# A change to a kernel

A Trainium2 kernel in raw Bass. Each change is traced through the code before it is run; then its result is given, and at the end why.

## The inputs

From the reference program:

~~~python
kernel_name = 'mk_flamingo_gated_d4_seqx_r8_309f21'
~~~

The reference program's inputs, by name, type and shape:

~~~text
x: float32 [2, 512, 128]
ctx_1024: float32 [2, 77, 128]
mask_Bx1xSxS2_if1: int32 [2, 1, 512, 77]
g_xattn: float32 [4]
g_ffn: float32 [4]
L0_xattn_w_sim: float32 [384]
L0_xattn_b_sim: float32 [1]
L0_xattn_W_qv: float32 [512, 128]
L0_xattn_b_qv: float32 [128]
L0_ffn_w1_shared: float32 [128, 512]
L0_ffn_w2_shared: float32 [512, 128]
L0_ffn_w1_routed: float32 [8, 128, 512]
L0_ffn_w2_routed: float32 [8, 512, 128]
L0_ffn_w_router: float32 [128, 8]
L1_xattn_Wq: float32 [128, 1024]
L1_xattn_Wk: float32 [128, 1024]
L1_xattn_Wv: float32 [128, 1024]
L1_xattn_Wo: float32 [1024, 128]
L1_ffn_w1: float32 [512, 128]
L1_ffn_b1: float32 [512]
L1_ffn_w2: float32 [128, 512]
L1_ffn_b2: float32 [128]
L2_xattn_Wq: float32 [128, 128]
L2_xattn_Wk: float32 [128, 128]
L2_xattn_Wv: float32 [128, 128]
L2_xattn_Wo: float32 [128, 128]
L2_xattn_bo: float32 [128]
L2_ffn_w_gate: float32 [512, 128]
L2_ffn_w_up: float32 [512, 128]
L2_ffn_w_down: float32 [128, 512]
L3_xattn_Wq: float32 [128, 128]
L3_xattn_bq: float32 [128]
L3_xattn_Wk: float32 [128, 128]
L3_xattn_bk: float32 [128]
L3_xattn_Wv: float32 [128, 128]
L3_xattn_bv: float32 [128]
L3_ffn_Wr: float32 [128, 8]
L3_ffn_br: float32 [8]
L3_ffn_W1: float32 [8, 128, 512]
L3_ffn_b1: float32 [8, 512]
L3_ffn_W2: float32 [8, 512, 128]
L3_ffn_b2: float32 [8, 128]
~~~

## The kernel

This version passes the check below. Parts that the changes do not touch are left out, as marked.

~~~python
from contextlib import ExitStack
import numpy as np
import concourse.bass as bass
from concourse import mybir
ALU = mybir.AluOpType
ACT = mybir.ActivationFunctionType
F32 = mybir.dt.float32
BF16 = mybir.dt.bfloat16
F32R = mybir.dt.float32r
I32 = mybir.dt.int32
U32 = mybir.dt.uint32
AX = mybir.AxisListType.X
P = 128
B, SEQ, D = 2, 512, 128
TB = SEQ // P
T = B * TB
R = 77
E = 8
FF = 512
C = FF // P
H = 16
HR = H * R
CH = -(-HR // P)
HB = 512 // R
HEADS = [(h, min(h + HB, H)) for h in range(0, H, HB)]
DH1, DH2 = 64, D // H
NK1 = H * DH1 // P
# ... lines 28 to 35 stand in the diff
QD = D // 4
QCH = [list(range(q * QH * R // P, ((q + 1) * QH * R - 1) // P + 1)) for q in range(4)]
EPS = 1e-5
MAGIC = 1.5 * 2.0 ** 23
# ... lines 40 to 42 left out
class Ring:
    def __init__(self, banks, full, free, keys):
        self.banks, self.full_sems, self.free_sems = banks, full, free
        self.use = {k: (i % len(banks), i // len(banks)) for i, k in enumerate(keys)}
        assert len(self.use) == len(keys)
    def bank(self, key):
        return self.banks[self.use[key][0]]
    def full(self, key):
        return self.full_sems[self.use[key][0]]
    def free(self, key):
        return self.free_sems[self.use[key][0]]
# ... lines 54 to 57 left out
    def filled(self, key):
        return self.full(key), self.use[key][1] + 1
    def freed(self, key):
        return self.free(key), self.use[key][1] + 1
def bank_keys():
# ... lines 63 to 66 left out
    s += [("maxT", "bat"), ("all", "bat"), "cw1"]
    t += [("aT0", b) for b in range(B)]
    s += [("hq", b) for b in range(B)]
    s += [("hc", b) for b in range(B)]
# ... lines 71 to 92 stand in the diff
        for n in range(T):
            if layer == "L2x" and n < B:
                s.append(("q2", n))
# ... lines 96 to 121 left out
def program(nc, a, out):
    ctx = ExitStack()
    with ctx:
        def sb(name, shape, dt=F32):
            return ctx.enter_context(nc.sbuf_tensor(name, shape, dt))
        def sem(name):
            return ctx.enter_context(nc.semaphore(name))
# ... lines 129 to 139 left out
        experts = sb("experts", [P, E + 1, 2, FF])
        wqT1 = sb("wqT1", [P, H * DH1 // P, D])
        wkv1 = sb("wkv1", [P, 2, H * DH1])
        wo1 = sb("wo1", [P, H * DH1 // P, D])
# ... lines 144 to 155 left out
        ident = sb("ident", [P, P])
# ... lines 157 to 159 left out
        iotaj = sb("iotaj", [P, NB])
        before = sb("before", [P, P], BF16)
# ... lines 162 to 164 left out
        G = sb("G", [P, 8])
# ... lines 166 to 168 left out
        m1 = sb("m1", [P, B, HR])
        n1 = sb("n1", [P, B, CH, D])
        kv2T = sb("kv2T", [P, 2, B * R])
        k2blk = sb("k2blk", [P, B, H, R])
        v2 = sb("v2", [P, B, CH, D])
        k3T = sb("k3T", [P, B * R])
        m3 = sb("m3", [P, B * R])
        cb3 = sb("cb3_row", [1, B * R])
        v3 = sb("v3", [R, B, D])
# ... lines 178 to 189 left out
        ln = sb("ln", [P, T, D])
        lnT = sb("lnT", [P, T, P])
        lnTf = lnT[:, :, :].rearrange("p t n -> p (t n)")
        att_all = sb("att_all", [P, B * TB * (R + P)])
# ... lines 194 to 206 left out
        pw = sb("pw", [P, K2, T])
        oh = sb("oh", [P, K2, T, E])
        taken = sb("taken", [P, T, E], BF16)
        nblk = sb("nblk", [P, 4, E])
# ... lines 211 to 217 stand in the diff
        acc = sb("acc", [P, B, TB, D])
        pmax = sb("pmax", [P, 4, H])
# ... lines 220 to 233 left out
        pr = sb("pr", [P, 3, HR])
        prT = sb("prT", [P, 2, CH, P])
        kv1T = hT[:, :, :, :].rearrange("p n c k -> p (n c k)")[:, 0:2 * NK1 * B * R].rearrange(
# ... lines 237 to 247 left out
        w1s = prodT
        w2s = acc[:, :, :, :].rearrange("p b t d -> p b (t d)")
# ... lines 250 to 265 stand in the diff
               hq_prod[:, :, :, :].rearrange("p w b n -> p (w b n)")[:, 0:HR]]
        b2_flat = m1[:, :, :].rearrange("p b n -> p (b n)")[0:1, 0:E * D]
# ... lines 268 to 272 left out
            return Ring(part, [sem(f"{name}{i}_full") for i in range(len(part))],
                        [sem(f"{name}{i}_free") for i in range(len(part))], keys)
# ... lines 275 to 281 stand in the diff
        ld_sem = {n: sem("loaded_" + n) for n in DMAS}
        def loaded(name):
            return ld_sem[name], 16 * DMAS[name]
        const_ready = sem("const_ready")
        pool_step = sem("pool_step")
        dve_step = sem("dve_step")
# ... lines 288 to 304 stand in the diff
        ln_ready = sem("ln_ready")
        var_ready = sem("var_ready")
# ... lines 307 to 309 left out
        att_ready = sem("att_ready")
# ... lines 311 to 331 left out
        def ln_done(layer, b):
            return ln_ready, 2 * LAYERS.index(layer) + b + 1
# ... lines 334 to 344 left out
        def _(sp):
            def ld(name, dst, src):
                sp.dma_start(dst, src).then_inc(ld_sem[name], 16)
# ... lines 348 to 364 left out
            ld("shared", experts[:, E, 1, :], a["w2_s"])
            ld("l1f", fw1[:, :], a["fw1"])
            ld("l1f", fw2[:, :, :], a["fw2"])
            ld("l1f", fb1[:, :], a["fb1"])
# ... lines 369 to 377 stand in the diff
            def weights(j):
                if j >= NW:
                    sp.wait_ge(*O.filled(("dn", j - NW)))
# ... lines 381 to 396 stand in the diff
                sp.wait_ge(y_stored[i], 16 * len(range(i, NB, 4)))
            for b in range(B):
                for k in range(K2):
                    r = k * T * P + b * SEQ
                    sp.dma_start(gy[:, k, b * TB:b * TB + TB, :],
                                 yt[r:r + SEQ, :].rearrange("(t p) d -> p t d", p=P)).then_inc(y_back[b], 16)
            sp.wait_ge(*ln_done("L1x", B - 1))
            ld("l3f", experts[:, 0:E, 0, :], a["w1_3"])
            ld("l3f", experts[:, 0:E, 1, :], a["w2_3"])
            sp.wait_ge(*O.filled(("L1x", B - 1)))
            ld("l3f", b2_flat, a["b2_3"])
            outr = out.rearrange("b (t p) d -> p (b t) d", p=P)
            for b in range(B):
                sp.wait_ge(x_final, b + 1)
                sp.dma_start(outr[:, b * TB:b * TB + TB, :], x[:, b * TB:b * TB + TB, :]).then_inc(stored, 16)
            sp.wait_ge(stored, 16 * B)
        @block.gpsimd
        def _(pool):
            pool.dma_start(gates[:, 0:4], a["g_xattn"].partition_broadcast(P)).then_inc(ld_sem["gates"], 16)
            pool.dma_start(gates[:, 4:8], a["g_ffn"].partition_broadcast(P)).then_inc(ld_sem["gates"], 16)
            pool.memset(minus_half[:, :], -0.5).then_inc(pool_step, 1)
            pool.memset(ident[:, :], 0.0).then_inc(pool_step, 1)
            pool.memset(headmask[:, :], 1.0).then_inc(pool_step, 1)
            pool.memset(ones[:, :], 1.0)
# ... lines 421 to 429 stand in the diff
            pool.affine_select(out=headmask[:, :], in_=headmask[:, :], compare_op=ALU.is_ge, fill=0.0,
                               base=0, pattern=[[-DH2, H]], channel_multiplier=1).then_inc(pool_step, 1)
            pool.wait_ge(pool_step, 4)
            pool.affine_select(out=headmask[:, :], in_=headmask[:, :], compare_op=ALU.is_ge, fill=0.0,
                               base=DH2 - 1, pattern=[[DH2, H]], channel_multiplier=-1).then_inc(const_ready, 1)
            pool.wait_ge(const_ready, 2)
            pool.tensor_copy(identb[:, :], ident[:, :]).then_inc(const_ready, 1)
            pool.iota(iotaj[:, :], pattern=[[1, NB]], base=0, channel_multiplier=0,
                      allow_small_or_imprecise_dtypes=True).then_inc(const_ready, 1)
            pool.memset(onesb[:, :], 1.0).then_inc(pool_step, 1)
            pool.wait_ge(pool_step, 5)
            pool.affine_select(out=before[:, :], in_=onesb[:, :], compare_op=ALU.is_ge, fill=0.0,
                               base=-1, pattern=[[1, P]], channel_multiplier=-1).then_inc(const_ready, 1)
            def inverse_root(layer):
                for b in range(B):
                    pool.wait_ge(*var_done(layer, b))
# ... lines 446 to 456 stand in the diff
                pool.tensor_tensor(bias[:, :], bias[:, :], G[:, gate:gate + 1].to_broadcast([P, D]),
                                   ALU.mult).then_inc(biased, 1)
                pool.wait_ge(biased, first + 1)
                for b in range(B):
                    rows = x[:, b * TB:b * TB + TB, :]
                    pool.wait_ge(*ln_done(layer, b))
                    pool.tensor_tensor(rows, rows, bias[:, :].unsqueeze(1).to_broadcast([P, TB, D]),
                                       ALU.add).then_inc(biased, 1)
            def normalise(layer):
                for n in range(T):
                    pool.wait_ge(p_recip, T * (layer == "L2x") + n + 1)
                    v = pr4[n % 4].rearrange("p (h r) -> p h r", h=H)
                    pool.tensor_tensor(v, v, psums[:, n % 4, 1, :].unsqueeze(2).to_broadcast([P, H, R]),
                                       ALU.mult).then_inc(p_ready, 1)
# ... lines 471 to 488 stand in the diff
            inverse_root("L1f")
            pool.wait_ge(*loaded("l2x"))
# ... lines 491 to 496 left out
        def _(act):
            def copy_out(ring_, key, dst, src):
                act.wait_ge(*ring_.filled(key))
                act.activation(dst, src, ACT.Copy).then_inc(ring_.free(key), 1)
            def copy_chunks(key, dst, c0, c1):
                bank = TR.bank(key)
                act.wait_ge(*TR.filled(key))
                full = min(c1, HR // P)
                ins = act.activation(dst[:, c0:full, :],
                                     bank[:, 0:(full - c0) * P].rearrange("p (c k) -> p c k", k=P), ACT.Copy)
                if full < c1:
                    ins = act.activation(dst[0:HR - full * P, full, :],
                                         bank[0:HR - full * P, (full - c0) * P:(full - c0 + 1) * P], ACT.Copy)
                ins.then_inc(TR.free(key), 1)
# ... lines 511 to 519 left out
            act.activation(G[:, :], gates[:, :], ACT.Tanh).then_inc(gates_ready, 1)
# ... lines 521 to 537 left out
            copy_out(S, "cw1", cw1[:, :, :], S.bank("cw1")[0:R, 0:B * D].rearrange("r (b d) -> r b d", b=B))
            probabilities(1)
            act.wait_ge(*S.freed(("all", "bat")))
            for b in range(B):
# ... lines 542 to 590 stand in the diff
                    act.wait_ge(*S.filled(("bu", GRP[g - 2][1] - 1)))
# ... lines 592 to 607 stand in the diff
                def exps(n):
                    act.wait_ge(*S.freed((layer, n, len(HEADS) - 1)))
# ... lines 610 to 635 left out
            for b in range(B):
                for c in range(C):
                    key = ("h1", b, c)
                    act.wait_ge(*S.filled(key))
                    act.activation(hT[:, b, c, :], S.bank(key)[:, :], ACT.Gelu, bias=wsc[:, 4 + c:5 + c],
                                   scale=wsc[:, 2:3]).then_inc(S.free(key), 1)
# ... lines 642 to 685 left out
        def _(pe):
            def acquire(ring_, key):
                if ring_.reused(key):
                    pe.wait_ge(*ring_.freed_before(key))
                return ring_.bank(key)
            def transpose_rows(layer, b, rows=ln):
                key = ("lnT", layer, b)
                bank = acquire(TR, key)
                pe.wait_ge(*ln_done(layer, b))
                for t in range(TB):
                    ins = pe.transpose(bank[:, t * P:t * P + P], rows[:, b * TB + t, 0:D], ident[:, :])
                ins.then_inc(TR.full(key), 1)
# ... lines 698 to 706 left out
            def transpose_quantised(layer, b):
# ... lines 708 to 712 left out
                ins.then_inc(TR.full(key), 1)
            def transpose_chunks(key, src, c0, c1, id_):
                bank = acquire(TR, key)
                for c in range(c0, c1):
                    n = min(P, HR - c * P)
                    ins = pe.transpose(bank[0:n, (c - c0) * P:(c - c0 + 1) * P], src[:, c * P:c * P + n], id_[:, :])
                ins.then_inc(TR.full(key), 1)
# ... lines 720 to 751 left out
            idle_work(acquire(S, ("maxT", "bat")), 4)
            transpose_rows("L0x", 1)
            idle_work(acquire(S, ("maxT", "bat")), 2)
            scores_0(1)
# ... lines 756 to 770 stand in the diff
                for t in range(TB):
                    ins = pe.transpose(bank[0:R, t * P:t * P + P], att[:, b, t, :], ident[:, :])
                ins.then_inc(TR.full(("aT0", b)), 1)
# ... lines 774 to 777 left out
            spread("bat", bmax[:, 1:1 + B]).then_inc(S.full(("all", "bat")), 1)
# ... lines 779 to 783 left out
            for b in range(B):
                bank = acquire(S, ("hq", b))
                pe.wait_ge(*TR.freed(("aT0", b)))
# ... lines 787 to 809 left out
            def m3_and_v3():
                bank = acquire(S, "m3")
                pe.wait_ge(*S.freed("k3"))
                pe.matmul(bank[:, 0:B * R], w3x[:, 0, :], k3T[:, :], start=True, stop=True)
                pe.matmul(bank[0:1, B * R:2 * B * R], b3x[:, 0:1], k3T[:, :], start=True, stop=True).then_inc(S.full("m3"), 1)
                bank = acquire(S, "v3")
                for b in range(B):
                    pe.matmul(bank[0:R, b * D:b * D + D], ctxT[:, b, :], w3x[:, 2, :], start=True, stop=False)
                    ins = pe.matmul(bank[0:R, b * D:b * D + D], ones[0:1, 0:R], row_bv3[:, :], start=False, stop=True)
                ins.then_inc(S.full("v3"), 1)
            def router(b):
                bank = acquire(S, ("router", b))
                pe.wait_ge(*lnT_done("L0f", b))
                for t in range(TB):
                    ins = pe.matmul(bank[:, t * E:t * E + E], lnT[:, b * TB + t, :], w_router[:, :], start=True, stop=True)
                ins.then_inc(S.full(("router", b)), 1)
# ... lines 826 to 837 stand in the diff
            pe.matmul(bank[:, 0:T * E], before[:, :], takenf, start=True, stop=False)
            for i in range(1, T):
                pe.matmul(bank[:, i * E:T * E], onesb[:, :], takenf[:, 0:(T - i) * E], start=False, stop=i == T - 1)
            for t in range(T):
# ... lines 842 to 855 stand in the diff
            pe.matmul(bank[:, B * R:2 * B * R], w2x[:, 2, :], ctxTf, start=True, stop=True).then_inc(S.full("kv2"), 1)
# ... lines 857 to 873 stand in the diff
                for t in range(TB):
                    for c in range(C):
                        ins = pe.matmul(bank[:, t * D:t * D + D], hT[:, b, c, t * P:t * P + P],
                                        experts[:, E, 1, c * P:c * P + P], start=(c == 0), stop=(c == C - 1))
# ... lines 878 to 894 stand in the diff
                pe.wait_ge(*S.freed(("bu", j)))
                for c in range(C):
                    ins = pe.matmul(bank[:, 0:D], hb[:, j % 3, c, :], experts[:, j % NW, 1, c * P:c * P + P],
# ... lines 898 to 920 stand in the diff
                    for i, (h0, h1) in enumerate(HEADS):
                        key = (layer, n, i)
                        bank = acquire(S, key)
                        o = bank[:, 0:(h1 - h0) * R]
# ... lines 925 to 933 left out
                def weighted(n):
# ... lines 935 to 937 left out
                    pe.wait_ge(*TR.freed(("pT", layer, n, len(TCH) - 1)))
# ... lines 939 to 1104 left out
        def _(dve):
            steps = [0]
            def step(ins):
                steps[0] += 1
                ins.then_inc(dve_step, 1)
                dve.wait_ge(dve_step, steps[0])
# ... lines 1111 to 1124 left out
            def normalise(layer, b, out=ln):
                statistics(layer, b)
                less_mean(layer, b, out)
            def update(key, b, gate, src=None):
                rows = x[:, b * TB:b * TB + TB, :]
# ... lines 1130 to 1133 left out
            def bc(v, n):
                return v.unsqueeze(2).to_broadcast([P, v.shape[1], n])
# ... lines 1136 to 1184 left out
            for b in range(B):
                key = ("hq", b)
                dve.wait_ge(*S.filled(key))
                dve.tensor_tensor(prodT[:, b, :], S.bank(key)[:, :], lnTf[:, b * SEQ:b * SEQ + SEQ],
                                  ALU.mult).then_inc(S.free(key), 1)
            for b in range(B):
                dve.wait_ge(*S.filled(("hc", b)))
                step(dve.reciprocal(bat[:, b, 3:4], S.bank(("hc", b))[:, 0:1]))
                dve.tensor_scalar(bat[:, b, 4:5], S.bank(("hc", b))[:, 1:2], bat[:, b, 3:4], None,
                                  ALU.mult).then_inc(S.free(("hc", b)), 1)
                dve.wait_ge(*S.freed(("hc", b)))
                dve.scalar_tensor_tensor(wb0[:, b, :], wqv0[:, 3, :], bat[:, b, 4:5], wqv0[:, 0, :], ALU.mult,
                                         ALU.add).then_inc(wb0_ready, 1)
# ... lines 1198 to 1204 left out
            def weight_quantise():
# ... lines 1206 to 1208 left out
                dve.tensor_scalar(wmax[:, 1:3], ident[0:2, 0:2], wmax[:, 0:1], None, ALU.mult).then_inc(S.free(key), 1)
# ... lines 1210 to 1213 left out
                dve.tensor_scalar(wsc[:, 14:17], S.bank(key)[:, 2:5], 1.0 / (D * FF), 1e-5, ALU.mult,
                                  ALU.max).then_inc(S.free(key), 1)
# ... lines 1216 to 1226 left out
                for w, q in ((fw1[:, :], fw1q[:, :]), (flat(fw2), flat(fw2q)), (fw_gu[:, 0, :], guq[:, 0, :]),
                             (fw_gu[:, 1, :], guq[:, 1, :]), (flat(fw_d), flat(dq))):
                    ins = dve.tensor_scalar(q, w, MAGIC, None, ALU.subtract)
                ins.then_inc(wq_ready, 1)
            weight_stats()
            dve.wait_ge(gates_ready, 1)
# ... lines 1233 to 1239 stand in the diff
                dve.wait_ge(*S.filled(key))
                dve.tensor_copy(logits[:, b * TB:b * TB + TB, :],
                                S.bank(key)[:, 0:TB * E].rearrange("p (t e) -> p t e", t=TB)).then_inc(S.free(key), 1)
# ... lines 1243 to 1253 left out
            dve.tensor_tensor(taken[:, :, :], oh[:, 0, :, :], oh[:, 1, :, :], ALU.add).then_inc(taken_ready, 1)
            dve.tensor_tensor(tw[:, 0, :], top[:, :, 1], top[:, :, 0], ALU.subtract).then_inc(gap_ready, 1)
            dve.wait_ge(*S.filled("rank"))
# ... lines 1257 to 1261 left out
            ins = dve.scalar_tensor_tensor(slot[:, :, :], nblk[:, 3, :].unsqueeze(1).to_broadcast([P, T, E]), float(P),
                                           bank[:, 0:T * E].rearrange("p (t e) -> p t e", t=T), ALU.mult, ALU.add)
            ins.then_inc(S.free("rank"), 1)
            dve.wait_ge(*S.freed("rank"))
# ... lines 1266 to 1276 stand in the diff
            dve.tensor_scalar(pw[:, 0, :], tw[:, 2, :], G[:, 4:5], None, ALU.mult)
            dve.scalar_tensor_tensor(pw[:, 1, :], tw[:, 1, :], G[:, 4:5], tw[:, 2, :], ALU.mult, ALU.mult)
            weight_quantise()
            head_blocks()
            def add_shared(b):
                key = ("shy", b)
                rows = x[:, b * TB:b * TB + TB, :]
                dve.wait_ge(*O.filled(key))
                dve.scalar_tensor_tensor(rows, O.bank(key)[:, :].rearrange("p (t d) -> p t d", t=TB), G[:, 4:5], rows,
                                         ALU.mult, ALU.add).then_inc(O.free(key), 1)
                dve.wait_ge(*O.freed(key))
            def combine(b):
                dve.wait_ge(y_back[b], 16 * K2)
                for t in range(b * TB, b * TB + TB):
                    step(dve.scalar_tensor_tensor(x[:, t, :], gy[:, 0, t, :], pw[:, 0, t:t + 1], x[:, t, :],
                                                  ALU.mult, ALU.add))
                    ins = dve.scalar_tensor_tensor(x[:, t, :], gy[:, 1, t, :], pw[:, 1, t:t + 1], x[:, t, :],
# ... lines 1294 to 1301 stand in the diff
                dve.wait_ge(*O.filled(key))
                dve.tensor_copy(ysb[:, j % 4, :], O.bank(key)[:, 0:D]).then_inc(O.free(key), 1)
# ... lines 1304 to 1306 left out
            def attention(layer, finish):
                base = T * (layer == "L2x")
                def less_max(n):
                    if n >= 4:
                        dve.wait_ge(*TR.filled(("pT", layer, n - 4, len(TCH) - 1)))
                    for i, (h0, h1) in enumerate(HEADS):
# ... lines 1313 to 1316 left out
                        dve.tensor_tensor(pr4[n % 4][:, h0 * R:h1 * R].rearrange("p (h r) -> p h r", h=h1 - h0), v,
                                          bc(pmax[:, n % 4, h0:h1], R), ALU.subtract).then_inc(S.free(key), 1)
                less_max(0)
                for n in range(T):
                    if 1 <= n < T - 1:
                        less_max(n + 1)
                    dve.wait_ge(p_exp, base + n + 1)
# ... lines 1324 to 1330 left out
            def finish_l1x(b):
                update(("L1x", b), b, 1)
                normalise("L1f", b)
                dve.wait_ge(*ln_done("L1f", b))
# ... lines 1335 to 1338 left out
            def total_scale(i, scale):
                key = ("maxT", i)
                dve.wait_ge(*S.filled(key))
                dve.tensor_reduce(hall[:, i:i + 1], S.bank(key)[0:1, 0:P], AX, ALU.max).then_inc(S.free(key), 1)
# ... lines 1343 to 1348 left out
            for b in range(B):
                rows = ln[:, b * TB:b * TB + TB, :]
# ... lines 1351 to 1369 left out
            for b in range(B):
                key = ("L1f", b)
                q, rows = qtmp[:, b, :, :], x[:, b * TB:b * TB + TB, :]
# ... lines 1373 to 1458 left out
            for b in range(B):
                rows, key = x[:, b * TB:b * TB + TB, :], ("L3f", b)
# ... lines 1461 to 1463 left out
def layout(i):
    def rows(w, n):
# ... lines 1466 to 1504 left out
~~~

## The check

Each version is built for the chip and then run in the instruction-level simulator with its race detector on. The run must end, and the outputs must be finite and agree with the reference within bounds. A version can fail by a data race, a semaphore race, a deadlock, NaN or inf, wrong values, a read of memory that it has not written, or a refusal by the build. The simulator fills memory that was never written with NaN and refuses most reads of bytes that still belong to an earlier tile.

## Change 1, to the kernel above

~~~diff
--- before.py
+++ after.py
@@ -28,8 +28,10 @@
 K2 = 2
 NB = (SEQ * B * K2 + E * (P - 1)) // P
 NW = E
-W = D + 4
-GRP = [(g, min(g + 4, NB)) for g in range(0, NB, 4)]
+GRP = [(g, min(g + 2, NB)) for g in range(0, NB, 2)]
+NX = 8
+AHEAD = 6
+PAIRS = 3
 HALVES = [(h, min(h + 3, half + H // 2)) for half in (0, H // 2) for h in range(half, half + H // 2, 3)]
 TCH = [(c, min(c + 4, CH)) for c in range(0, CH, 4)]
 QH = H // 4
@@ -71,22 +73,29 @@
     o += [("L0x", b) for b in range(B)]
     s += [("kv1", 0, i) for i in range(3)]
     t += [("lnT", "L0f", b) for b in range(B)]
-    s += [("router", 0), ("m1", 0), ("router", 1), ("m1", 1), "rank"]
+    s += [("router", 0), ("m1", 0), ("m1", PAIRS), ("router", 1), "rank"]
     s += [("kv1", 1, i) for i in range(3)]
-    s += [("m1", i) for i in range(2, len(HALVES))]
-    s += [("maxT", "w"), ("n1T", 0), ("n1T", 1), ("all", "w")]
-    s += [("n1T", i) for i in range(2, len(HALVES))]
-    s += ["kv2", "k3", "m3", "v3"]
-    t += [("n1", b, i) for b in range(B) for i in range(len(TCH))]
-    s += [("sh", 0, c) for c in range(C)]
-    t += [("v2", b, i) for b in range(B) for i in range(len(TCH))]
-    o += [("shy", 0)]
-    for g, (j0, j1) in enumerate(GRP):
-        t.append(("xgT", g))
+    s += [("maxT", "w"), "perm"]
+    s += [("m1", i + h) for i in range(1, PAIRS) for h in (0, PAIRS)]
+    s += [("all", "w"), "kv2", "k3"]
     for j in range(NB):
         s.append(("bu", j))
-        o.append(("dn", j))
+        if j % 2 == 0:
+            t.append(("xgT", j // 2))
+        if j < PAIRS:
+            s += [("n1T", j), ("n1T", j + PAIRS)]
+        elif j < PAIRS + B * len(TCH):
+            t.append(("n1", (j - PAIRS) // len(TCH), (j - PAIRS) % len(TCH)))
+        elif j < PAIRS + B * len(TCH) + C:
+            s.append(("sh", 0, j - PAIRS - B * len(TCH)))
+        elif j < PAIRS + B * len(TCH) + C + TB:
+            o.append(("shy", 0, j - PAIRS - B * len(TCH) - C))
+        if j >= 2:
+            o.append(("dn", j - 2))
+    o += [("dn", NB - 2), ("dn", NB - 1)]
     s += [("sh", 1, c) for c in range(C)]
+    t += [("v2", b, i) for b in range(B) for i in range(len(TCH))]
+    s += ["m3", "v3"]
     o += [("shy", 1)]
     for layer in ("L1x", "L2x"):
         t += [("lnT", layer, b) for b in range(B)]
@@ -211,7 +220,11 @@
         slot = sb("slot", [P, T, E])
         slots = sb("slots", [P, K2, T, E])
         posf = sb("posf", [P, K2, T])
-        pos = sb("pos", [P, K2, T], U32)
+        blkf = sb("blkf", [P, K2, T])
+        lof = sb("lof", [P, K2, T])
+        source1 = sb("source1", [P, 2, NB])
+        source = sb("source", [P, NB], U32)
+        back = sb("back", [P, NB], U32)
         eidf = sb("eidf", [P, NB])
         eid = sb("eid", [P, NB], U32)
         hT = sb("hT", [P, 2, C, TB * P])
@@ -250,16 +263,21 @@
         ctxTf = ctxT[:, :, :].rearrange("p b r -> p (b r)")
         ex_flat = experts[:, :, :, :].rearrange("p e w n -> p (e w n)")
         b1_flat = b1_3[:, :, :].rearrange("p e c -> p (e c)")
-        xs = pr[:, :, :].rearrange("p n c -> p (n c)")[:, 0:NB * W].rearrange("p (j d) -> p j d", j=NB)
-        back = xs.bitcast(U32)
+        xs = pr[:, 0, 0:NX * D].rearrange("p (j d) -> p j d", j=NX)
         prTf = prT[:, :, :, :].rearrange("p n c k -> p (n c k)")
-        xgT = prTf[:, 0:2 * 4 * P].rearrange("p (g n) -> p g n", g=2)
+        xgT = prTf[:, 0:2 * 2 * P].rearrange("p (g n) -> p g n", g=2)
         hb = prTf[:, 2 * 4 * P:2 * 4 * P + 3 * C * P].rearrange("p (n c k) -> p n c k", n=3, c=C)
         gy = ex_flat[:, 0:K2 * T * D].rearrange("p (k t d) -> p k t d", k=K2, t=T)
         ysb = acc[:, 0, :, :]
-        lnk = prTf[:, 0:T * W].rearrange("p (t d) -> p t d", t=T)
-        lnk1 = prTf[:, T * W:2 * T * W].rearrange("p (t d) -> p t d", t=T)
+        in_slot = prTf[:, 2 * 4 * P:2 * 4 * P + K2 * T * P // 2].bitcast(BF16).rearrange("p (k t n) -> p k t n", k=K2, t=T)
+        in_blk = att_all[:, 0:K2 * T * NB // 2].bitcast(BF16).rearrange("p (i j) -> p i j", j=NB)
+        coded = att_all[:, K2 * T * NB // 2:3 * K2 * T * NB // 2].bitcast(BF16).rearrange(
+            "p (i w j) -> p i w j", w=2, j=NB)
         past = acc[:, 1, 0:2, :].rearrange("p a d -> p (a d)")[:, 0:NB * E].rearrange("p (j e) -> p j e", j=NB)
+        iotap = acc[:, 1, 2, :]
+        codes = acc[:, 1, 3, 0:K2 * T]
+        lane = acc[:, 1, 3, K2 * T:K2 * T + 1]
+        dump = acc[:, 1, 3, D - NB:D]
         nT = pr[:, 1:1 + B, :]
         pr4 = [pr[:, 0, :], pr[:, 1, :], pr[:, 2, :], att_all[:, 0:HR]]
         v2T = [wkv1[:, :, :].rearrange("p w n -> p (w n)")[:, 0:HR],
@@ -275,7 +293,7 @@
         S = ring("S", banks[0:4], s_keys)
         TR = ring("T", banks[4:6], t_keys)
         O = ring("O", banks[6:8], o_keys)
-        xg = nc.dram_tensor("xg", (NB * P, W), F32, kind="Internal").ap()
+        lnd = nc.dram_tensor("lnd", (K2 * T * P, D), F32, kind="Internal").ap()
         yt = nc.dram_tensor("yt", (K2 * T * P + NB * P, D), F32, kind="Internal").ap()
         DMAS = {"x0": 1, "x1": 1, "ctx": 3, "gates": 2, "l0x": 4, "wk1": 1, "l1x": 3, "l2x": 2, "l3x": 3, "mask": 1,
                 "l1f": 4, "l2f": 2, "l3f": 6, "shared": 2}
@@ -288,17 +306,17 @@
         gates_ready = sem("gates_ready")
         m0_ready = sem("m0_ready")
         v2T_ready = sem("v2T_ready")
-        zero_ready = sem("zero_ready")
-        xg_zero = sem("xg_zero")
+        rows_stored = sem("rows_stored")
+        coded_ready = sem("coded_ready")
+        in_slot_ready = sem("in_slot_ready")
+        source_ready = sem("source_ready")
+        back_ready = sem("back_ready")
         taken_ready = sem("taken_ready")
-        pos_ready = sem("pos_ready")
         eid_ready = sem("eid_ready")
-        scattered = [sem(f"scattered{i}") for i in range(T // 2)]
         xs_loaded = [sem(f"xs{g}_loaded") for g in range(len(GRP))]
         w_loaded = [sem(f"w{i}_loaded") for i in range(NW)]
         y_stored = [sem(f"y{i}_stored") for i in range(4)]
         y_back = [sem(f"y_back{b}") for b in range(B)]
-        rows_copied = sem("rows_copied")
         pen_ready = sem("pen_ready")
         wstat_ready = sem("wstat_ready")
         wq_ready = sem("wq_ready")
@@ -369,9 +387,6 @@
             ld("l1f", b2_1[:, :], a["b2_1"].partition_broadcast(P))
             ld("l2f", fw_gu[:, :, :], a["fw_gu"])
             ld("l2f", fw_d[:, :, :], a["fw_d"])
-            sp.wait_ge(zero_ready, 1)
-            sp.dma_start(xg.rearrange("(j p) d -> p j d", p=P),
-                         xs[:, :, :]).then_inc(xg_zero, 16)
             ld("l3f", wr3[:, :], a["wr3"])
             ld("l3f", br3[:, :], a["br3"])
             ld("l3f", b1_3[:, :, :], a["b1_3"])
@@ -381,16 +396,20 @@
                 e = sp.value_load(eid[0:1, j:j + 1], min_val=0, max_val=E - 1)
                 sp.dma_start(experts[:, j % NW, :, :].rearrange("p w n -> p (w n)"),
                              a["w12_0"][bass.ds(e * P, P), :]).then_inc(w_loaded[j % NW], 16)
+            for b in range(B):
+                sp.wait_ge(*ln_done("L0f", b))
+                for k in range(K2):
+                    r = k * T * P + b * SEQ
+                    sp.dma_start(lnd[r:r + SEQ, :].rearrange("(t p) d -> p t d", p=P),
+                                 ln[:, b * TB:b * TB + TB, :]).then_inc(rows_stored, 16)
             sp.wait_ge(eid_ready, 1)
-            for j in range(1 + T // 2):
-                if j > 0:
-                    sp.wait_ge(scattered[j - 1], 16 * 2 * K2)
-                weights(j)
-            sp.wait_ge(*TR.filled(("n1", B - 1, len(TCH) - 1)))
-            for g, (j0, j1) in enumerate(GRP):
-                sp.dma_start(xs[:, j0:j1, :],
-                             xg[j0 * P:j1 * P, :].rearrange("(j p) d -> p j d", p=P)).then_inc(xs_loaded[g], 16)
-            for j in range(1 + T // 2, NB):
+            weights(0)
+            weights(1)
+            for g in range(NW // 2 - 1):
+                sp.wait_ge(xs_loaded[g], 16 * 2)
+                weights(2 * g + 2)
+                weights(2 * g + 3)
+            for j in range(NW, NB):
                 weights(j)
             sp.wait_ge(*O.filled(("dn", NB - 1)))
             for i in range(4):
@@ -421,9 +440,14 @@
             pool.memset(magic[:, :], MAGIC)
             pool.iota(iota8[:, :], pattern=[[1, E]], base=0, channel_multiplier=0,
                       allow_small_or_imprecise_dtypes=True).then_inc(const_ready, 1)
-            for k, rows in enumerate((lnk, lnk1)):
-                pool.iota(rows[:, :, D:W].bitcast(I32), pattern=[[P, T], [0, W - D]], base=k * T * P,
-                          channel_multiplier=1)
+            pool.iota(iotap[:, :], pattern=[[1, P]], base=0, channel_multiplier=0,
+                      allow_small_or_imprecise_dtypes=True)
+            pool.iota(codes[:, :], pattern=[[1, K2 * T]], base=0, channel_multiplier=0,
+                      allow_small_or_imprecise_dtypes=True)
+            pool.iota(lane[:, :], pattern=[[0, 1]], base=1, channel_multiplier=1,
+                      allow_small_or_imprecise_dtypes=True)
+            pool.iota(dump[:, :], pattern=[[P, NB]], base=K2 * T * P + 1, channel_multiplier=1,
+                      allow_small_or_imprecise_dtypes=True)
             pool.wait_ge(pool_step, 3)
             pool.affine_select(out=ident[:, :], in_=ident[:, :], compare_op=ALU.not_equal, fill=1.0,
                                base=0, pattern=[[-1, P]], channel_multiplier=1).then_inc(const_ready, 1)
@@ -446,11 +470,6 @@
                     pool.tensor_tensor(rstd[:, b * TB:b * TB + TB], var[:, b, :], minus_half[:, :],
                                        ALU.pow).then_inc(rstd_ready, 1)
             inverse_root("L0x")
-            pool.wait_ge(att_ready, B)
-            pool.memset(xs[:, :, :], 0.0).then_inc(pool_step, 1)
-            pool.wait_ge(pool_step, 6)
-            pool.iota(xs[:, :, D:W].bitcast(I32), pattern=[[P, NB], [0, W - D]], base=K2 * T * P,
-                      channel_multiplier=1).then_inc(zero_ready, 1)
             def add_bias(layer, bias, gate):
                 first = (B + 1) * (layer == "L2x")
                 pool.wait_ge(gates_ready, 1)
@@ -471,18 +490,22 @@
             pool.wait_ge(*loaded("l0x"))
             add_bias("L0x", bqv0, 0)
             inverse_root("L0f")
-            pool.wait_ge(xg_zero, 16)
-            pool.wait_ge(pos_ready, 1)
-            pool.wait_ge(rows_copied, B)
-            for t in range(T):
-                for k, rows in enumerate((lnk, lnk1)):
-                    pool.indirect_dma_start(out=xg, out_offset=bass.IndirectOffsetOnAxis(ap=pos[:, k, t:t + 1], axis=0),
-                                            in_=rows[:, t, :], in_offset=None).then_inc(scattered[t // 2], 16)
+            def gather(j):
+                if j >= NX:
+                    pool.wait_ge(*TR.filled(("xgT", (j - NX) // 2)))
+                pool.indirect_dma_start(out=xs[:, j % NX, :], out_offset=None, in_=lnd,
+                                        in_offset=bass.IndirectOffsetOnAxis(ap=source[:, j:j + 1], axis=0)
+                                        ).then_inc(xs_loaded[j // 2], 16)
+            pool.wait_ge(rows_stored, 16 * K2 * B)
+            pool.wait_ge(source_ready, 1)
+            for j in range(AHEAD):
+                gather(j)
+            pool.wait_ge(back_ready, 1)
             for j in range(NB):
-                if j % 4 == 0:
-                    pool.wait_ge(xs_loaded[j // 4], 16)
+                if j + AHEAD < NB:
+                    gather(j + AHEAD)
                 pool.wait_ge(*O.freed(("dn", j)))
-                pool.indirect_dma_start(out=yt, out_offset=bass.IndirectOffsetOnAxis(ap=back[:, j, D:D + 1], axis=0),
+                pool.indirect_dma_start(out=yt, out_offset=bass.IndirectOffsetOnAxis(ap=back[:, j:j + 1], axis=0),
                                         in_=ysb[:, j % 4, :], in_offset=None).then_inc(y_stored[j % 4], 16)
             inverse_root("L1x")
             normalise("L1x")
@@ -542,49 +565,27 @@
                 act.activation(bat[:, b, 8:12], bat[:, b, 8:12], ACT.Exp,
                                accum_out=bat[:, b, 2:3]).then_inc(bat_exp, 1)
             def copy_heads(name, dst, first, last):
-                for i in range(first, last):
+                for i in [i + h for i in range(first, last) for h in (0, PAIRS)]:
                     h0, h1 = HALVES[i]
                     copy_out(S, (name, i), dst[:, :, h0 * R:h1 * R].rearrange("p b (h r) -> p h b r", r=R),
                              S.bank((name, i))[:, 0:(h1 - h0) * B * R].rearrange("p (h b r) -> p h b r", b=B, r=R))
-            def rows_again(b):
-                act.wait_ge(*ln_done("L0f", b))
-                act.activation(lnk1[:, b * TB:b * TB + TB, 0:D], lnk[:, b * TB:b * TB + TB, 0:D],
-                               ACT.Copy).then_inc(rows_copied, 1)
             keys_values_1(0)
             transposed("L0f", 0)
-            rows_again(0)
             copy_heads("m1", m1, 0, 1)
             transposed("L0f", 1)
-            rows_again(1)
-            copy_heads("m1", m1, 1, 2)
             act.wait_ge(gap_ready, 1)
             act.activation(tw[:, 1, :], tw[:, 0, :], ACT.Exp).then_inc(gap_exp, 1)
             load_table(1, ACT.Silu)
             keys_values_1(1)
-            copy_heads("m1", m1, 2, len(HALVES))
-            act.wait_ge(xg_zero, 16)
-            copy_heads("n1T", nT, 0, len(HALVES))
+            copy_heads("m1", m1, 1, PAIRS)
             copy_out(S, "kv2", kv2T[:, :, :], S.bank("kv2")[:, 0:2 * B * R].rearrange("p (w r) -> p w r", w=2))
             act.wait_ge(*loaded("l3x"))
             act.wait_ge(*S.filled("k3"))
             act.activation(k3T[:, :], S.bank("k3")[:, 0:B * R], ACT.Identity, bias=b3x[:, 1:2]).then_inc(S.free("k3"), 1)
-            for b in range(B):
-                for i, (c0, c1) in enumerate(TCH):
-                    copy_chunks(("n1", b, i), n1[:, b, :, :], c0, c1)
-                if b == 0:
-                    act.wait_ge(*S.filled("m3"))
-                    act.activation(cb3[:, :], S.bank("m3")[0:1, B * R:2 * B * R], ACT.Copy)
-                    act.activation(m3[:, :], S.bank("m3")[:, 0:B * R], ACT.Copy).then_inc(S.free("m3"), 1)
-                    copy_out(S, "v3", v3[:, :, :], S.bank("v3")[0:R, 0:B * D].rearrange("r (b d) -> r b d", b=B))
-            def shared(b):
-                for c in range(C):
-                    key = ("sh", b, c)
-                    act.wait_ge(*S.filled(key))
-                    act.activation(hT[:, b, c, :], S.bank(key)[:, :], ACT.Silu).then_inc(S.free(key), 1)
-            shared(0)
-            for bb in range(B):
-                for j, (c0, c1) in enumerate(TCH):
-                    copy_chunks(("v2", bb, j), v2[:, bb, :, :], c0, c1)
+            def shared_silu(b, c):
+                key = ("sh", b, c)
+                act.wait_ge(*S.filled(key))
+                act.activation(hT[:, b, c, :], S.bank(key)[:, :], ACT.Silu).then_inc(S.free(key), 1)
             def group(g):
                 n = (GRP[g][1] - GRP[g][0]) * P
                 if g >= 2:
@@ -592,16 +593,31 @@
                 copy_out(TR, ("xgT", g), xgT[:, g % 2, 0:n], TR.bank(("xgT", g))[:, 0:n])
             group(0)
             for j in range(NB):
-                if j % 4 == 1 and j // 4 + 1 < len(GRP):
-                    group(j // 4 + 1)
                 key = ("bu", j)
                 act.wait_ge(*S.filled(key))
                 if j >= 3:
                     act.wait_ge(*O.filled(("dn", j - 3)))
                 act.activation(hb[:, j % 3, :, :], S.bank(key)[:, :].rearrange("p (c k) -> p c k", c=C),
                                ACT.Silu).then_inc(S.free(key), 1)
-            shared(1)
+                if j % 2 == 0 and j // 2 + 1 < len(GRP):
+                    group(j // 2 + 1)
+                if j < PAIRS:
+                    copy_heads("n1T", nT, j, j + 1)
+                elif j < PAIRS + B * len(TCH):
+                    bb, i = divmod(j - PAIRS, len(TCH))
+                    copy_chunks(("n1", bb, i), n1[:, bb, :, :], *TCH[i])
+                elif j < PAIRS + B * len(TCH) + C:
+                    shared_silu(0, j - PAIRS - B * len(TCH))
+            for c in range(C):
+                shared_silu(1, c)
             load_table(2, ACT.Exp)
+            for bb in range(B):
+                for j, (c0, c1) in enumerate(TCH):
+                    copy_chunks(("v2", bb, j), v2[:, bb, :, :], c0, c1)
+            act.wait_ge(*S.filled("m3"))
+            act.activation(cb3[:, :], S.bank("m3")[0:1, B * R:2 * B * R], ACT.Copy)
+            act.activation(m3[:, :], S.bank("m3")[:, 0:B * R], ACT.Copy).then_inc(S.free("m3"), 1)
+            copy_out(S, "v3", v3[:, :, :], S.bank("v3")[0:R, 0:B * D].rearrange("r (b d) -> r b d", b=B))
             transposed("L1x", 0)
             def attention(layer, scale, after):
                 base = T * (layer == "L2x")
@@ -756,15 +772,17 @@
             idle_work(acquire(S, ("maxT", "bat")), 4)
             def per_head(name, w, weight, first, last):
                 for i in range(first, last):
-                    h0, h1 = HALVES[i]
-                    key = (name, i)
-                    bank = acquire(S, key)
+                    low, high = HALVES[i], HALVES[i + PAIRS]
+                    low_bank, high_bank = acquire(S, (name, i)), acquire(S, (name, i + PAIRS))
                     pe.wait_ge(*S.freed(("kv1", w, 2)))
-                    for h in range(h0, h1):
-                        p0, c = DH1 * (h // NK1), h % NK1
-                        ins = pe.matmul(bank[:, (h - h0) * B * R:(h - h0 + 1) * B * R], weight[p0:p0 + DH1, c, :],
-                                        kv1T[p0:p0 + DH1, w, c, :], start=True, stop=True)
-                    ins.then_inc(S.full(key), 1)
+                    n = low[1] - low[0]
+                    for d in range(n):
+                        for q, (h0, bank) in enumerate(((low[0], low_bank), (high[0], high_bank))):
+                            ins = pe.matmul(bank[:, d * B * R:(d + 1) * B * R],
+                                            weight[q * DH1:q * DH1 + DH1, (h0 + d) % NK1, :],
+                                            kv1T[q * DH1:q * DH1 + DH1, w, (h0 + d) % NK1, :], start=True, stop=True)
+                            if d == n - 1:
+                                ins.then_inc(S.full((name, i + q * PAIRS)), 1)
             def probabilities(b):
                 bank = acquire(TR, ("aT0", b))
                 pe.wait_ge(att_ready, b + 1)
@@ -826,12 +844,11 @@
             pe.wait_ge(*loaded("wk1"))
             keys_values_1(0)
             pe.wait_ge(*loaded("l1x"))
-            transpose_rows("L0f", 0, lnk)
+            transpose_rows("L0f", 0)
             router(0)
             per_head("m1", 0, wqT1, 0, 1)
-            transpose_rows("L0f", 1, lnk)
+            transpose_rows("L0f", 1)
             router(1)
-            per_head("m1", 0, wqT1, 1, 2)
             bank = acquire(S, "rank")
             takenf = taken[:, :, :].rearrange("p t e -> p (t e)")
             pe.wait_ge(taken_ready, 1)
@@ -842,14 +859,21 @@
                 ins = pe.matmul(bank[:, T * E:T * E + E], onesb[:, :], taken[:, t, :], start=(t == 0), stop=(t == T - 1))
             ins.then_inc(S.full("rank"), 1)
             keys_values_1(1)
-            per_head("m1", 0, wqT1, 2, len(HALVES))
             pe.wait_ge(wstat_ready, 1)
             columns_up("w", wstat[:, 0:2])
-            per_head("n1T", 1, wo1, 0, 2)
+            bank = acquire(S, "perm")
+            pe.wait_ge(coded_ready, 1)
+            for k in range(K2):
+                pe.wait_ge(in_slot_ready, k + 1)
+                for t in range(T):
+                    i = k * T + t
+                    ins = pe.matmul(bank[:, 0:2 * NB], in_slot[:, k, t, :], coded[:, i, :, :].rearrange("p w j -> p (w j)"),
+                                    start=(i == 0), stop=(i == K2 * T - 1))
+            ins.then_inc(S.full("perm"), 1)
+            per_head("m1", 0, wqT1, 1, PAIRS)
             spread("w", wmax[:, 1:3])
             pe.matmul(S.bank(("all", "w"))[:, 2:5], ones[:, :], wstat[:, 2:5],
                       start=True, stop=True).then_inc(S.full(("all", "w")), 1)
-            per_head("n1T", 1, wo1, 2, len(HALVES))
             pe.wait_ge(*loaded("l2x"))
             bank = acquire(S, "kv2")
             pe.matmul(bank[:, 0:B * R], w2x[:, 1, :], ctxTf, start=True, stop=True)
@@ -857,17 +881,17 @@
             pe.wait_ge(*loaded("l3x"))
             bank = acquire(S, "k3")
             pe.matmul(bank[:, 0:B * R], w3x[:, 1, :], ctxTf, start=True, stop=True).then_inc(S.full("k3"), 1)
-            pe.wait_ge(*S.freed(("n1T", len(HALVES) - 1)))
-            for b in range(B):
-                for i, (c0, c1) in enumerate(TCH):
-                    transpose_chunks(("n1", b, i), nT[:, b, :], c0, c1, ident)
-                if b == 0:
-                    m3_and_v3()
-            def shared_up(b):
+            def shared_up_part(b, c):
+                bank = acquire(S, ("sh", b, c))
+                pe.matmul(bank[:, :], experts[:, E, 0, c * P:c * P + P], lnTf[:, b * SEQ:b * SEQ + SEQ],
+                          start=True, stop=True).then_inc(S.full(("sh", b, c)), 1)
+            def shared_down_part(t):
+                bank = acquire(O, ("shy", 0, t))
+                pe.wait_ge(*S.freed(("sh", 0, C - 1)))
                 for c in range(C):
-                    bank = acquire(S, ("sh", b, c))
-                    pe.matmul(bank[:, :], experts[:, E, 0, c * P:c * P + P], lnTf[:, b * SEQ:b * SEQ + SEQ],
-                              start=True, stop=True).then_inc(S.full(("sh", b, c)), 1)
+                    ins = pe.matmul(bank[:, 0:D], hT[:, 0, c, t * P:t * P + P], experts[:, E, 1, c * P:c * P + P],
+                                    start=(c == 0), stop=(c == C - 1))
+                ins.then_inc(O.full(("shy", 0, t)), 1)
             def shared_down(b):
                 bank = acquire(O, ("shy", b))
                 pe.wait_ge(*S.freed(("sh", b, C - 1)))
@@ -878,17 +902,17 @@
                 ins.then_inc(O.full(("shy", b)), 1)
             def group(g):
                 bank = acquire(TR, ("xgT", g))
-                pe.wait_ge(xs_loaded[g], 16)
+                pe.wait_ge(xs_loaded[g], 16 * (GRP[g][1] - GRP[g][0]))
                 for j in range(*GRP[g]):
-                    ins = pe.transpose(bank[:, (j % 4) * P:(j % 4 + 1) * P], xs[:, j, 0:D], ident[:, :])
+                    ins = pe.transpose(bank[:, (j % 2) * P:(j % 2 + 1) * P], xs[:, j % NX, :], ident[:, :])
                 ins.then_inc(TR.full(("xgT", g)), 1)
             def block_up(j):
                 bank = acquire(S, ("bu", j))
-                pe.wait_ge(*TR.freed(("xgT", j // 4)))
+                pe.wait_ge(*TR.freed(("xgT", j // 2)))
                 pe.wait_ge(w_loaded[j % NW], 16 * (j // NW + 1))
                 for c in range(C):
                     ins = pe.matmul(bank[:, c * P:c * P + P], experts[:, j % NW, 0, c * P:c * P + P],
-                                    xgT[:, j // 4 % 2, j % 4 * P:(j % 4 + 1) * P], start=True, stop=True)
+                                    xgT[:, j // 2 % 2, j % 2 * P:(j % 2 + 1) * P], start=True, stop=True)
                 ins.then_inc(S.full(("bu", j)), 1)
             def block_down(j):
                 bank = acquire(O, ("dn", j))
@@ -898,23 +922,33 @@
                                     start=(c == 0), stop=(c == C - 1))
                 ins.then_inc(O.full(("dn", j)), 1)
             pe.wait_ge(*loaded("shared"))
-            shared_up(0)
+            group(0)
+            for j in range(NB):
+                block_up(j)
+                if j % 2 == 0 and j // 2 + 1 < len(GRP):
+                    group(j // 2 + 1)
+                if j < PAIRS:
+                    per_head("n1T", 1, wo1, j, j + 1)
+                elif j < PAIRS + B * len(TCH):
+                    bb, i = divmod(j - PAIRS, len(TCH))
+                    pe.wait_ge(*S.freed(("n1T", len(HALVES) - 1)))
+                    transpose_chunks(("n1", bb, i), nT[:, bb, :], *TCH[i], ident)
+                elif j < PAIRS + B * len(TCH) + C:
+                    shared_up_part(0, j - PAIRS - B * len(TCH))
+                elif j < PAIRS + B * len(TCH) + C + TB:
+                    shared_down_part(j - PAIRS - B * len(TCH) - C)
+                if j >= 2:
+                    block_down(j - 2)
+            block_down(NB - 2)
+            block_down(NB - 1)
+            for c in range(C):
+                shared_up_part(1, c)
+            shared_down(1)
             for bb in range(B):
                 pe.wait_ge(v2T_ready, bb + 1)
                 for j, (c0, c1) in enumerate(TCH):
                     transpose_chunks(("v2", bb, j), v2T[bb], c0, c1, ident)
-            shared_down(0)
-            group(0)
-            for j in range(NB):
-                block_up(j)
-                if j % 4 == 1 and j // 4 + 1 < len(GRP):
-                    group(j // 4 + 1)
-                if j >= 2:
-                    block_down(j - 2)
-            block_down(NB - 2)
-            block_down(NB - 1)
-            shared_up(1)
-            shared_down(1)
+            m3_and_v3()
             transpose_rows("L1x", 0)
             def attention(layer):
                 def scores(n):
@@ -1233,7 +1267,7 @@
             for b in range(B):
                 dve.wait_ge(biased, b + 2)
                 update(("L0x", b), b, 0)
-                normalise("L0f", b, lnk)
+                normalise("L0f", b)
             dve.wait_ge(const_ready, 6)
             for b in range(B):
                 key = ("router", b)
@@ -1266,11 +1300,31 @@
             step(dve.tensor_tensor(slots[:, :, :, :], oh[:, :, :, :],
                                    slot[:, :, :].unsqueeze(1).to_broadcast([P, K2, T, E]), ALU.mult))
             step(dve.tensor_reduce(posf[:, :, :], slots[:, :, :, :], AX, ALU.add))
-            dve.tensor_copy(pos[:, :, :], posf[:, :, :]).then_inc(pos_ready, 1)
+            step(dve.tensor_scalar(blkf[:, :, :], posf[:, :, :], 0.5 - P / 2, 1.0 / P, ALU.add, ALU.mult))
+            step(dve.tensor_scalar(blkf[:, :, :], blkf[:, :, :], MAGIC, MAGIC, ALU.add, ALU.subtract))
+            dve.scalar_tensor_tensor(lof[:, :, :], blkf[:, :, :], -float(P), posf[:, :, :], ALU.mult, ALU.add)
+            step(dve.tensor_tensor(in_blk[:, :, :], iotaj[:, :].unsqueeze(1).to_broadcast([P, K2 * T, NB]),
+                                   bc(blkf[:, :, :].rearrange("p k t -> p (k t)"), NB), ALU.is_equal))
+            dve.tensor_tensor(coded[:, :, 0, :], in_blk[:, :, :], bc(codes[:, :], NB), ALU.mult)
+            dve.tensor_scalar(coded[:, :, 1, :], in_blk[:, :, :], lane[:, 0:1], None, ALU.mult).then_inc(coded_ready, 1)
+            for k in range(K2):
+                dve.tensor_tensor(in_slot[:, k, :, :], iotap[:, :].unsqueeze(1).to_broadcast([P, T, P]),
+                                  bc(lof[:, k, :], P), ALU.is_equal).then_inc(in_slot_ready, 1)
             step(dve.tensor_tensor(past[:, :, :], nblk[:, 2, :].unsqueeze(1).to_broadcast([P, NB, E]),
                                    iotaj[:, :].unsqueeze(2).to_broadcast([P, NB, E]), ALU.is_le))
             step(dve.tensor_reduce(eidf[:, :], past[:, :, :], AX, ALU.add))
             dve.tensor_scalar(eid[:, :], eidf[:, :], float(E - 1), None, ALU.min).then_inc(eid_ready, 1)
+            key = "perm"
+            bank = S.bank(key)
+            dve.wait_ge(*S.filled(key))
+            step(dve.tensor_copy(source1[:, 1, :], bank[:, NB:2 * NB]))
+            dve.scalar_tensor_tensor(source1[:, 0, :], bank[:, 0:NB], float(P), source1[:, 1, :], ALU.mult,
+                                     ALU.add).then_inc(S.free(key), 1)
+            dve.wait_ge(*S.freed(key))
+            dve.tensor_scalar(source[:, :], source1[:, 0, :], -1.0, 0.0, ALU.add, ALU.max).then_inc(source_ready, 1)
+            step(dve.scalar_tensor_tensor(source1[:, 1, :], source1[:, 0, :], 0.5, dump[:, :], ALU.is_lt, ALU.mult))
+            dve.scalar_tensor_tensor(back[:, :], source1[:, 0, :], -1.0, source1[:, 1, :], ALU.add,
+                                     ALU.add).then_inc(back_ready, 1)
             dve.wait_ge(gap_exp, 1)
             step(dve.tensor_scalar(tw[:, 2, :], tw[:, 1, :], 1.0, None, ALU.add))
             step(dve.reciprocal(tw[:, 2, :], tw[:, 2, :]))
@@ -1294,8 +1348,16 @@
                                                    ALU.mult, ALU.add)
                 step(ins)
                 normalise("L1x", b)
-            add_shared(0)
+            def add_shared_part(t):
+                key = ("shy", 0, t)
+                dve.wait_ge(*O.filled(key))
+                dve.scalar_tensor_tensor(x[:, t, :], O.bank(key)[:, 0:D], G[:, 4:5], x[:, t, :],
+                                         ALU.mult, ALU.add).then_inc(O.free(key), 1)
+                dve.wait_ge(*O.freed(key))
             for j in range(NB):
+                t = j + 2 - PAIRS - B * len(TCH) - C
+                if 0 <= t < TB:
+                    add_shared_part(t)
                 key = ("dn", j)
                 if j >= 4:
                     dve.wait_ge(y_stored[j % 4], 16 * (j // 4))
~~~

### Trace

1. Hunks in order.
 - Constants: GRP now in twos; NX=8, AHEAD=6, PAIRS=3.
 - `bank_keys`: new order for S, TR and O, with xgT, n1T, n1, sh and shy mixed into the block loop.
 - Tensors: `pos` out; blkf, lof, source1, source, back in. xs shrinks to 8 slots in pr[0]; in_slot, in_blk, coded, iotap, codes, lane, dump are views.
 - DRAM: xg becomes lnd. Semaphores: rows_stored, coded_ready, in_slot_ready, source_ready, back_ready replace the scatter ones.
 - SP: the zero store goes, ln rows are stored to lnd, and weights are paced by xs_loaded.
 - Pool: new iotas; the memset/iota of xs goes; a rolling gather comes in.
 - ACT, PE, DVE: paired halves, rearranged loops, perm matmuls, add_shared_part, v2 and m3/v3 moved to the end.

2. Sizes. NB = (2048 + 1016)//128 = 23. GRP has 12 groups, the last being (22, 23). HR = 1232, CH = 10, TCH = (0,4),(4,8),(8,10), so B*len(TCH) = 6. HALVES = (0,3),(3,6),(6,8),(8,11),(11,14),(14,16), so PAIRS=3 matches low with high halves. For q=0, `(h0 + d) % NK1` is 0..7; for q=1, h0=8 gives 0..7 again with partition base 64. This agrees with the old `h // NK1` and `h % NK1`.

3. Do row tiles of one pair share a bank? Keys ("m1", i) and ("m1", i+3) are adjacent in s, and S has four banks, so they lie in different banks. The PSUM page forbids different row tiles in one bank at once; that does not arise here. Each last matmul increments its own full semaphore, and matmuls complete in program order.

4. S order before the blocks. Keys: router0, m1_0, m1_3, router1, rank, kv1 of w=1, maxT w, perm, m1_1, m1_4, m1_2, m1_5, all w, kv2, k3. PE: router(0), per_head(0,1), router(1), rank, keys_values_1(1), columns_up, perm, per_head(1,3), spread, kv2, k3. These match. ACT's copy_heads visits 0,3 and then 1,4,2,5, also matching. In perm, `start=(i == 0)` and the stop at i=15 form one group over 46 columns, under one bank.

5. Gathers. gather(j) adds 16 to xs_loaded[j//2]; group waits for 16*2, or 16 for the last group. Only the total of both is awaited, so partial completions do not satisfy it. gather(8) waits for TR.filled(("xgT", 0)), meaning slots 0 and 1 have been transposed. Source indices are clamped at 0 from below. lnd is awaited at 16*2*2 = 64 by rows_stored, which is its four stores. SP waits on xs_loaded[0..2], which covers gathers 0..5 = AHEAD, so Pool issues them without needing a block.

6. Views. in_slot takes 1024 floats at prTf offset 1024, ending at 2048 of 2560; hb writes 1024..2560 only after bu(0), which PE issues after its perm matmuls. xgT uses 0..512. coded ends at 3*184 = 552 of att_all. iotap, codes, lane and dump lie in acc[:,1,2:4], while past uses acc[:,1,0:2] up to 184. `w2s` aliases all of acc; its users are in lines left out, so whether it overwrites the iotas cannot be settled from the print.

7. TR order in the block loop. bank_keys appends xgT j//2 at even j, and n1 chunk j-3 for j=3..8. With a the index of xgT0:
 - a xgT0, a+1 xgT1, a+2 n1#0 (j=3), a+3 xgT2 (j=4), a+4 n1#1 (j=4), a+5 n1#2 (j=5), a+6 xgT3 (j=6), a+7 n1#3, a+8 n1#4, a+9 xgT4, a+10 n1#5.
 
 PE runs `group(0)` before the loop and `group(j // 2 + 1)` at even j:
 - xgT0; j=0: xgT1; j=2: xgT2; j=3: n1#0; j=4: xgT3 then n1#1; j=5: n1#2.
 
 The orders differ by one group: PE fills xgT3 before n1#1, yet the ring puts n1#1 two places before xgT3.

8. Does the mismatch matter? TR is `banks[4:6]`, two banks; `self.use` maps a key to (i % 2, i // 2). Let a's use number be k.
 - xgT2 (a+3) at j=2: other-parity bank, use after xgT1. It waits for xgT1's free; ACT does that in group(1) at j=0. It passes.
 - n1#0 (a+2) at j=3: needs xgT0 freed. It passes.
 - xgT3 (a+6) at j=4: use number k+3. `acquire` waits on `freed_before`, whose body is left out; by its name, with `freed` being use+1, it asks for k+3 frees of that bank. The users are a, a+2, a+4, giving k + xgT0 + n1#0 = k+2 when n1#1 has not run. The third free must come from n1#1.

9. Can n1#1 be freed otherwise? Its fill is `transpose_chunks(("n1", bb, i), ...)` on PE at j=4, after `group(3)` in the same in-order stream. ACT frees it in copy_chunks after TR.filled of it, and ACT itself reaches group(3) first. DVE has no share in this key. So PE stands at acquire(TR, ("xgT", 3)) for ever; ACT stands in its group(3), Pool on O.freed of a dn block, SP on O.filled. Parity of a does not matter, since a+4 and a+6 share a bank either way.

10. Is there relief from the old semantics? In the removed keys all xgT stood consecutively after n1 and v2, so issuing a group early changed nothing. The interleaving with n1 is new.

11. The remaining orders. S in the loop: bu j, then n1T j and j+3, or sh; PE issues the same. O: shy part at j=13..16, then dn j-2; PE issues shared_down_part before block_down. DVE adds part t at j = t+11, that is before dn j = t+11, matching. The tail order sh1, v2, m3, v3, shy1 is consistent per ring.

12. Weighing. The TR cycle at block 4 is met on every schedule, provided freed_before means what its name and its counterpart say. The possible overwrite of the iotas through w2s is unseen. The forecast is a hang, with PE waiting for a bank whose earlier holder it has yet to fill.

Verdict before the run: it deadlocks (chance of passing: 4 in 100).

### Result

The version deadlocked.

~~~text
DeadlockException: Deadlock detected!
simulate(): machine quiescent with 9 timeline(s) still parked — deadlock:
  Core 0: PE waits for ACT, ACT waits for PE.
  Core 0: PE is stuck at I-1636 (EventSemaphore, just before kernel.py:907): T0_free (Sem110) is 5 and must be >= 6. ACT I-874 (Activation, kernel.py:523) would add 1, but ACT is stuck at it; 44 more instructions would add to it.
  Core 0: ACT is stuck at I-874 (Activation, kernel.py:523): T0_full (Sem108) is 5 and must be >= 7. PE I-1638 (Matmult, kernel.py:907) would add 1, but comes 2 instructions after I-1636, where PE is stuck; 44 more instructions would add to it.
  Core 0: SP is stuck at I-252 (TensorLoad, kernel.py:396): O0_full (Sem112) is 2 and must be >= 3. PE I-1650 (Matmult, kernel.py:921) would add 1, but comes 12 instructions after I-1636, where PE is stuck; 19 more instructions would add to it.
  Core 0: DVE is stuck at I-3243 (TensorCopy, kernel.py:1365): O0_full (Sem112) is 2 and must be >= 3. PE I-1650 (Matmult, kernel.py:921) would add 1, but comes 12 instructions after I-1636, where PE is stuck; 19 more instructions would add to it.
  Core 0: PL is stuck at I-574 (RegisterMove, just before kernel.py:508): O0_free (Sem114) is 2 and must be >= 3. ACT I-1167 (Activation, kernel.py:523) would add 1, but comes 178 instructions after I-874, where ACT is stuck; 18 more instruc
~~~

## Trying a fix

Steps 7 to 9 found it: `xgT` 3 is on T0, where PE needs T0_free 6 and has 5, while ACT awaits T0_full 7 and has 5. The sixth fill and free belong to `("n1", 0, 1)`, behind both. `bank_keys` must list `xgT` one group ahead, as both engines run.

~~~diff
--- before.py
+++ after.py
@@ -79,8 +79,9 @@
     s += [("m1", i + h) for i in range(1, PAIRS) for h in (0, PAIRS)]
     s += [("all", "w"), "kv2", "k3"]
+    t.append(("xgT", 0))
     for j in range(NB):
         s.append(("bu", j))
-        if j % 2 == 0:
-            t.append(("xgT", j // 2))
+        if j % 2 == 0 and j // 2 + 1 < len(GRP):
+            t.append(("xgT", j // 2 + 1))
         if j < PAIRS:
             s += [("n1T", j), ("n1T", j + PAIRS)]
~~~

The key order becomes xgT 0, 1, 2, n1#0, xgT 3, n1#1, n1#2, xgT 4, which is the order of fills on PE and of copies on ACT; each acquire then waits only on earlier copies. All 12 groups keep one key each, the last added at j = 20. Pool's slot waits read the same map. The S and O orders already agree. The remaining risk is a race or wrong value after block 4, which the stall hid. Chance of passing: 86 in 100.

The patched version passed the check.

The run confirms that no second fault was hidden behind the stall in the simulator; the patched version was not run on a chip. The patch cures the fault: the T key list now follows the fills of PE and the copies of ACT. No wait is added, and the prefetch of groups, the paired halves and the work mixed into the block loop all stay. The S and O lists needed no mending.

## Why change 1 failed

A ring gives each key a bank and a use number from its place in the list, so two keys in one bank must be filled and copied out in list order. This comes from `self.use` in `Ring` and from the in-order streams of PE and ACT. Before the change no other T key lay between two `xgT` keys, so prefetching a group kept that order. A chip would hang too: the Trainium skill's page "Debugging Trainium Hangs" names unsatisfiable semaphore waits as a cause (not run).

The trace in hindsight. The forecast was right. Steps 7 to 9 decided it, by laying key order against issue order and counting frees. Their k+2 held and k+3 needed match the printed 5 and 6 with k = 3. Step 8 rested on the left-out body of `freed_before`, read from its name; the message's counts support that reading. Step 9's places for Pool and SP also match the message. Step 6 left open whether `w2s` overwrites the iotas in `acc`. The patched version keeps those lines and passes the simulator check, so no fault shows there.

To carry over. When a change interleaves work from different loops through a ring of shared banks, write the key list beside the order in which the producer fills the keys and the order in which the consumers copy them out, prefetched groups included, and check each pair of keys that falls in one bank.
